# A change to a kernel

A Trainium2 kernel in raw Bass. Each change is traced through the code before it is run; then its result is given, and at the end why.

## The inputs

From the reference program:

~~~python
kernel_name = 'mk_cond_seq_d2_seqx_r4_d69f15'
~~~

The reference program's inputs, by name, type and shape:

~~~text
x: float32 [16, 256, 256]
cond_1024: float32 [16, 256]
condB_cfgscale: float32 [16]
L0_cond_norm_in_w: float32 [256]
L0_cond_pre_w: float32 [256, 256]
L0_cond_harm_w: float32 [256, 16]
L0_cond_harm_b: float32 [256]
L0_cond_style_w: float32 [256, 256]
L0_cond_merge_w: float32 [256, 512]
L0_cond_merge_b: float32 [256]
L0_cond_ffn_w1: float32 [1024, 256]
L0_cond_ffn_b1: float32 [1024]
L0_cond_ffn_w2: float32 [256, 1024]
L0_cond_ffn_b2: float32 [256]
L0_cond_norm_out_w: float32 [256]
L1_cond_W_ada: float32 [256, 256]
L1_cond_b_ada: float32 [256]
L1_cond_ln1_g: float32 [256]
L1_cond_ln1_b: float32 [256]
L1_cond_Wqkv: float32 [3072, 256]
L1_cond_qn_g: float32 [64]
L1_cond_qn_b: float32 [64]
L1_cond_kn_g: float32 [64]
L1_cond_kn_b: float32 [64]
L1_cond_Wout: float32 [256, 1024]
L1_cond_mlp_g: float32 [256]
L1_cond_mlp_b: float32 [256]
L1_cond_Wgate: float32 [8, 256]
L1_cond_fc1s: float32 [8, 1024, 256]
L1_cond_b1s: float32 [8, 1024]
L1_cond_fc2s: float32 [8, 256, 1024]
L1_cond_b2s: float32 [8, 256]
~~~

## The kernel

This version passes the check below. Parts that the changes do not touch are left out, as marked.

~~~python
from contextlib import ExitStack
import numpy as np
import concourse.bass as bass
from concourse import mybir
F32 = mybir.dt.float32
F32R = mybir.dt.float32r
I32 = mybir.dt.int32
U32 = mybir.dt.uint32
ALU = mybir.AluOpType
ACT = mybir.ActivationFunctionType
AX = mybir.AxisListType.X
P = 128
NB, T, D = 16, 256, 256
TT, KT = T // P, D // P
TOKENS = NB * T
# ... lines 16 to 26 left out
def live(b):
    return not isinstance(b, int) or 0 <= b < NB
# ... lines 29 to 46 left out
        self.before = self.base + self.n
# ... lines 48 to 97 left out
def build(nc, a, out):
    top = ExitStack()
    with top:
# ... lines 101 to 108 left out
        x1_rows = nc.dram_tensor("x1_rows", [TOKENS, D], F32).ap()
# ... lines 110 to 126 left out
        norm_sems = sems(mid, "x1_in spread_in spread_out normed_x tr_h out_h a_hi a_lo x1_out")
# ... lines 128 to 133 left out
        first_block(nc, a, exponent, banks, ident, x1_rows, hbias, cols, target_rows, load_attention,
                    (landing, qk_raw, v_raw, center, att_loaded, hi_done, lo_pool), rows_of, sbuf, sems)
        attention(nc, exponent, (landing, o_raw, wgate, hi_done, lo_pool, stored), rows_of, banks, ident, x1_rows, hbias, cols, x2_rows, logit,
# ... lines 137 to 143 left out
def first_block(nc, a, exponent, banks, ident, x1_rows, hbias, cols, target_rows, load_attention, weights, rows_of, sbuf, sems):
    landing, qk_raw, v_raw, center, att_loaded, hi_done, lo_pool = weights
    wq_h, wq_l, x_t, fold, fold_h, fold_l, stats, moment, var_eps, rstd, norm_sems = rows_of
    x1_in, spread_in, spread_out, normed_x, tr_h, out_h, a_hi, a_lo, x1_out = norm_sems
    s = ExitStack()
    with s:
# ... lines 150 to 155 left out
        space, taken = landing[:, :, :].rearrange("p i n -> p (i n)"), 0
        def part(rows, n):
            nonlocal taken
            taken += n
            return space[0:rows, taken - n:taken]
        raw = part(P, 5632)
        cond_t, silu_t, style_w, ada_w = (part(P, KT * n).rearrange("p (k n) -> p k n", k=KT) for n in (NB, NB, D, D))
        harm, harm_w, harm_b = part(16, T), part(16, D), part(P, D)
        trow, tsq, tss, cfg = part(NB, D + 2), part(NB, D), part(NB, 1), part(NB, 1)
        (consts_in, tables_in, biases_in, lo_dve, silu_done, setup_done, hbias_done,
         gate_sum, gate_done, target_sq, target_ready, target_root, row_done, row_out, pre_w_in, merge_w_in, w1_in, w2_in) = sems(
            s, "consts_in tables_in biases_in lo_dve silu_done setup_done hbias_done "
               "gate_sum gate_done target_sq target_ready target_root row_done row_out pre_w_in merge_w_in w1_in w2_in")
        pieces = [(pre_h, pre_l, 0, KT * D, a["pre_w"], KT, pre_w_in), (mrg_h, mrg_l, 512, 2 * KT * D, a["merge_w"], 2 * KT, merge_w_in),
                  (w1_h, w1_l, 1536, KT * F1, a["ffn_w1"], KT, w1_in), (w2_h, w2_l, 3584, F1 // P * D, a["ffn_w2"], F1 // P, w2_in)]
        def load_piece(eng, i):
            _, _, at, n, src, k, arrived = pieces[i]
            eng.dma_start(raw[:, at:at + n].rearrange("p (k n) -> p k n", k=k), src.rearrange("(k p) n -> p k n", p=P)).then_inc(arrived, 16)
        def high_part(eng, i):
            hi, _, at, n, _, _, arrived = pieces[i]
            eng.wait_ge(arrived, 16)
            nc.scalar.activation(hi[:, :, :].rearrange("p k n -> p (k n)"), raw[:, at:at + n], ACT.Copy).then_inc(hi_done, 1)
        def low_part(eng, ops, i):
            hi, lo, at, n, _, _, _ = pieces[i]
            eng.wait_ge(hi_done, i + 1)
            return ops.tensor_tensor(lo[:, :, :].rearrange("p k n -> p (k n)"), raw[:, at:at + n],
                                     hi[:, :, :].rearrange("p k n -> p (k n)").bitcast(F32), ALU.subtract)
        x_again, x_b2, x1 = (sbuf(s, n, [P, TT, D]) for n in ("x_again", "x_b2", "x1"))
        xT = sbuf(s, "xT", [P, KT, T])
        xT_h, xT_l = (sbuf(s, f"xT_{p}", [P, KT, T], F32R) for p in "hl")
        trow_b = sbuf(s, "trow_b", [P, D + 2])
        junk_act, junk = sbuf(s, "junk_act", [P, 2, TT, D]), sbuf(s, "junk", [P, D])
        x_sums, x_root, g_sums, g_root, y_sums, y_root = (sbuf(s, n, [P, TT]) for n in "x_sums x_root g_sums g_root y_sums y_root".split())
        dots, mix, keep = (sbuf(s, n, [P, TT]) for n in ("dots", "mix", "keep"))
        xn = sbuf(s, "xn", [P, TT, D])
        ones = sbuf(s, "ones_row", [1, P])
        xnT = sbuf(s, "xnT", [P, KT, T + 3])
        pair = sbuf(s, "pair", [P, KT, T + 2])
        gf = sbuf(s, "gf", [P, TT, D])
        gfs = sbuf(s, "gfs", [P, TT, D])
        blend = sbuf(s, "blend", [P, TT, D])
        bl_h, bl_l = (sbuf(s, f"bl_{p}", [P, KT, T], F32R) for p in "hl")
        y = sbuf(s, "y", [P, TT, D])
        hn = sbuf(s, "hn", [P, TT, D])
        hT = sbuf(s, "hT", [P, KT, T])
        h_h, h_l = (sbuf(s, f"h_{p}", [P, KT, T], F32R) for p in "hl")
        hid = sbuf(s, "hid", [P, F1 // P, T])
        hid_h, hid_l = (sbuf(s, f"hid_{p}", [P, F1 // P, T], F32R) for p in "hl")
        xn_bank, pre_bank, mrg_bank, out_bank, hn_bank, bl_bank = banks[0], banks[1], banks[2], banks[3], banks[6], banks[7]
        ffn_bank = banks[4:6]
        (exponent_set, x_in, xT_in, row_in, x_squared, x_scaled, x_kept, xn_T, xnT_out, padded, paired, folded, fold_split,
         pre_done, gf_done, gf_squared, dotted, blended, bl_T, bl_hi, bl_lo, xT_hi, xT_lo, mrg_done, y_done, y_squared,
         hn_done, h_T, hT_out, h_split, ffn1_done, gelu_done, hid_hi, hid_lo, ffn2_done, x1_done, x_again_in,
         x_ready, x_rooted, g_ready, g_rooted, y_ready, y_rooted, centered, wq_hi, wv_hi, wq_lo, q_scaled, links) = sems(s, "exponent_set x_in xT_in row_in x_squared x_scaled x_kept xn_T xnT_out padded paired folded fold_split "
                       "pre_done gf_done gf_squared dotted blended bl_T bl_hi bl_lo xT_hi xT_lo mrg_done y_done y_squared "
                       "hn_done h_T hT_out h_split ffn1_done gelu_done hid_hi hid_lo ffn2_done x1_done x_again_in "
                       "x_ready x_rooted g_ready g_rooted y_ready y_rooted centered wq_hi wv_hi wq_lo q_scaled first_links")
        FIRST, LAST = -4, NB
        wq_banks = [banks[i] for i in (0, 1, 2, 6, 0, 1, 2, 6)]
        row_bank = banks[7]
        def at(t, step):
            return isinstance(t, int) and t == step
        def first(b):
            return isinstance(b, int) and b == 0
        def steps(step):
            for t in range(FIRST, LAST + 1):
                step(t)
        with nc.Block() as block:
            @block.sync
            def _(sp):
                def load_x(b):
                    sp.dma_start(x_t[:, :, :], a["x"][bass.ds(b * T, T), :].rearrange("(t p) d -> p t d", p=P)).then_inc(x_in, 16)
                def load_row(b):
                    sp.dma_start(trow_b[:, :], target_rows[bass.ds(b, 1), :].to_broadcast([P, D + 2])).then_inc(row_in, 16)
                load_x(0)
                sp.dma_start(ident[:, :], a["ident"]).then_inc(tables_in, 16)
                sp.dma_start(cols[:, :], a["cols"]).then_inc(tables_in, 16)
                for t, src in ((cond_t, a["cond"].rearrange("(k p) b -> p k b", p=P)),
                               (style_w, a["style_w"].rearrange("(k p) n -> p k n", p=P)), (cfg, a["cfg"]),
                               (harm, a["harm"]), (harm_w, a["harm_w"]), (harm_b, a["harm_b"].unsqueeze(0).to_broadcast([P, D])),
# ... lines 236 to 241 stand in the diff
                        sp.wait_ge(setup_done, 3)
                        sp.wait_ge(gate_sum, 1)
                        sp.wait_ge(hbias_done, 1)
                        load_attention(sp)
                    b = t + 3
                    if live(b) and not at(t, -3):
                        wait(sp, blended, 1, b - 1, 1)
                        load_row(b)
                    b = t
                    if live(b):
                        wait(sp, x_kept, 1, b - 1, 1)
                        sp.dma_start(x_again[:, :, :], a["x"][bass.ds(b * T, T), :].rearrange("(t p) d -> p t d", p=P)).then_inc(x_again_in, 16)
                    b = t + 3
                    if live(b):
                        wait(sp, xT_lo, 1, b - 1, 1)
                        sp.dma_start(xT[:, :, :], a["xT"][bass.ds(b * D, D), :].rearrange("(k p) t -> p k t", p=P)).then_inc(xT_in, 16)
                    if at(t, -3):
                        for tile, src in ((merge_b, a["merge_b"]), (ffn_b2, a["ffn_b2"])):
                            sp.dma_start(tile[:, :], src.unsqueeze(0).to_broadcast([P, D])).then_inc(biases_in, 16)
                        sp.wait_ge(row_done, 1)
                        sp.dma_start(target_rows, trow).then_inc(row_out, 16)
                        sp.wait_ge(row_out, 16)
                    b = t + 5
                    if live(b):
                        wait(sp, x_scaled, 1, b - 1, 1)
                        load_x(b)
                    b = t - 1
                    if live(b):
                        wait(sp, x1_done, 1, b, 1)
                        sp.dma_start(x1_rows[bass.ds(b * T, T), :].rearrange("(t p) d -> p t d", p=P), x1[:, :, :]).then_inc(x1_out, 16)
                    if at(t, NB - 3):
                        sp.wait_ge(x_scaled, NB)
                        sp.wait_ge(x1_out, 16)
                        sp.dma_start(x_t[:, :, :], x1_rows[0:T, :].rearrange("(t p) d -> p t d", p=P)).then_inc(x1_in, 16)
                steps(step)
            @block.tensor
            def _(pe):
                def transposes(bank, src):
                    for k in range(KT):
                        for t in range(TT):
                            last = nc.tensor.transpose(bank[:, k * T + t * P:k * T + (t + 1) * P], src[:, t, k * P:(k + 1) * P], ident[:, :])
                    return last
                def setup_products():
                    pe.wait_ge(consts_in, 16 * 7)
                    for k in range(KT):
                        last = nc.tensor.matmul(banks[3][0:NB, 0:D], cond_t[:, k, :], style_w[:, k, :],
                                                start=(k == 0), stop=(k == KT - 1))
                    last.then_inc(setup_done, 1)
                    for t in range(TT):
                        last = nc.tensor.matmul(banks[4][:, t * D:(t + 1) * D], harm[:, t * P:(t + 1) * P], harm_w, start=True, stop=True)
                    last.then_inc(setup_done, 1)
                def ada_products():
                    pe.wait_ge(silu_done, 1)
                    for m in range(KT):
                        for k in range(KT):
                            last = nc.tensor.matmul(banks[5][:, m * NB:(m + 1) * NB], ada_w[:, k, m * P:(m + 1) * P],
                                                    silu_t[:, k, :], start=(k == 0), stop=(k == KT - 1))
                    last.then_inc(setup_done, 1)
                def pre(b):
                    if first(b):
                        pe.wait_ge(lo_dve, 1)
                    wait(pe, fold_split, 1, b, 1)
                    wait(pe, gf_done, 1, b - 1, 1)
                    for t in range(TT):
                        last = product(nc, pre_bank[:, t * D:(t + 1) * D],
                                       lambda k: (fold_h[:, k, t * P:(t + 1) * P], fold_l[:, k, t * P:(t + 1) * P]),
                                       lambda k: (pre_h[:, k, :], pre_l[:, k, :]), range(KT))
                    last.then_inc(pre_done, 1)
                    if first(b):
                        pe.wait_ge(exponent_set, 2)
                        pe.wait_ge(row_done, 1)
                        nc.tensor.matmul(bl_bank[:, 0:D + 2], ones[:, :], trow[0:1, :], start=True, stop=True).then_inc(setup_done, 1)
                def ffn1(b, g):
                    if first(b):
                        pe.wait_ge(lo_dve, 2)
                        pe.wait_ge(gate_sum, 1)
                        pe.wait_ge(hbias_done, 1)
                    wait(pe, h_split, 1, b, 1)
                    wait(pe, gelu_done, G1, b, g - 1)
                    for m in (2 * g, 2 * g + 1):
# ... lines 322 to 366 left out
                def step(t):
# ... lines 368 to 390 left out
                    if at(t, NB - 1):
                        pe.wait_ge(normed_x, TT)
                        pe.wait_ge(bl_lo, NB)
                        transposes(row_bank, x_t).then_inc(tr_h, 1)
# ... lines 395 to 422 left out
            def _(act):
# ... lines 424 to 440 left out
                def step(t):
# ... lines 442 to 484 left out
                    if live(next_):
                        wait(act, x_in, 16, next_, 16)
                        wait(act, x_rooted, 1, next_ - 1, 1)
                        squares(x_t, junk_act[:, 0, :, :], x_sums).then_inc(x_squared, 1)
# ... lines 489 to 503 left out
                    if at(t, NB - 1):
                        act.wait_ge(tr_h, 1)
# ... lines 506 to 581 left out
            def _(dve):
# ... lines 583 to 594 left out
                def step(t):
# ... lines 596 to 630 left out
                    if at(t, NB - 1):
                        dve.wait_ge(spread_out, 1)
                        for n in range(TT):
                            nc.vector.tensor_scalar(x_t[:, n, :], x_t[:, n, :], moment[:, n, 0:1], rstd[:, n:n + 1], ALU.subtract, ALU.mult).then_inc(normed_x, 1)
# ... lines 635 to 694 left out
                    if live(old):
                        wait(dve, ffn2_done, TT, old, TT)
                        wait(dve, x_kept, 1, old, 1)
                        wait(dve, x1_out, 16, old - 1, 16)
# ... lines 699 to 702 left out
                    if live(next_):
                        wait(dve, x_rooted, 1, next_, 1)
                        wait(dve, xn_T, 1, next_ - 1, 1)
                        for i in range(TT):
                            last = nc.vector.tensor_scalar(xn[:, i, :], x_t[:, i, :], x_root[:, i:i + 1], None, ALU.mult)
                        last.then_inc(x_scaled, 1)
                    if at(t, NB - 2):
                        dve.wait_ge(x1_in, 16)
                        for n in range(TT):
                            last = nc.vector.bn_stats(stats[:, n, :], x_t[:, n, :])
# ... lines 713 to 762 left out
    before = (t, s - 1) if s > 0 else (t - 1, PAIRS - 1)
# ... lines 764 to 778 left out
def attention(nc, exponent, weights, rows_of, banks, ident, x1_rows, hbias, cols, x2_rows, logit, out, a, halves, sbuf, sems):
    landing, o_raw, wgate, wo_hi, wo_lo, (x2_stored, x2n_stored, ew_stored) = weights
    FIRST_HI, FIRST_LO = 4, 1
    wq_h, wq_l, x1, aT, a_h, a_l, stats, moment, var_eps, rstd, norm_sems = rows_of
    x1_in, spread_in, spread_out, normed_x, tr_h, out_h, a_hi, a_lo, x1_out = norm_sems
    s = ExitStack()
    with s:
# ... lines 786 to 796 left out
        qT_h, qT_l, kT_h, kT_l = (sbuf(s, n, [P, 12, T], F32R) for n in ("qT_h", "qT_l", "kT_h", "kT_l"))
# ... lines 798 to 806 left out
        tr, chunk_bank, score_bank, pT_bank, o_bank = banks[0], banks[1:3], banks[3:5], banks[5:7], banks[7]
        (x1_again_in, tr_proj, tr_x2, tr_gates, tr_qk, out_proj, out_x2, out_gates, out_qk,
         qk_hi, qk_lo, chunk_done, chunk_out, summed, rooted, seeded, normed, scored, lowest, exped, inverted, shared, pT_done, pT_act, pT_dve,
         pv_done, o_hi, o_lo, x2_done, ew_piece, out_spread, out_root, out_normed, links) = sems(
            s, "x1_again_in tr_proj tr_x2 tr_gates tr_qk out_proj out_x2 out_gates out_qk "
               "qk_hi qk_lo chunk_done chunk_out summed rooted seeded normed scored lowest exped inverted shared pT_done pT_act pT_dve "
               "pv_done o_hi o_lo x2_done ew_piece out_spread out_root out_normed att_links")
        def first(b):
            return isinstance(b, int) and b == 0
        last_proj = chunk_bank[0], tr
        def proj_bank(b, n):
            return chunk_bank[n] if b < NB - 2 else tr
        def fill_bank(b):
            return score_bank[0] if b >= NB - 2 else tr
        def closing(b):
            return isinstance(b, int) and b == NB - 1
        def o_at(q, its):
            return q + 2 * its if q < 2 else q + 2
        def alone(b, q):
            return (b, q) >= (NB - 2, PAIRS - 2)
        def values_bank(b, q):
            if alone(b, q):
                return (o_bank if q % 2 else chunk_bank[1])[:, 0:T]
            return o_bank[:, q % 2 * T:(q % 2 + 1) * T]
        def result_of(b, q, n):
            return values_bank(b, q) if n == 1 else o_bank[:, :]
        def o_part(o, q, its, n):
            return o[:, o_at(q, its):o_at(q, its) + n, :].rearrange("p k t -> p (k t)")
        def wait_x2(eng, b):
            if closing(b):
                wait(eng, out_proj, TT, b, TT)
            else:
                wait(eng, x2_done, 1, b, 1)
        def block_of(parts, j, its):
            e = QK_ORDER[j]
            part = parts[e % QKC // 2]
            at = 4 + 4 * its if e % 2 else 0
            return part[:, at:at + 4, e // QKC * P:(e // QKC + 1) * P]
        def raw_block(j):
            return raw[:, QK_ORDER[j], :].rearrange("p (m n) -> p m n", m=4)
        drained = {"h": out_h, "x2": out_x2, "gates": out_gates, "qk": out_qk}
        def tr_free(eng, t, name, j):
            at = [f[:2] for f in TR_FILLS].index((name, j))
            while True:
                at -= 1
                if at < 0:
                    at, t = at + len(TR_FILLS), t - 1
                    if isinstance(t, int) and t < -3:
                        return
                n, j, _ = TR_FILLS[at]
                b = t + TR_LAG[n]
                if live(b):
                    eng.wait_ge(drained[n], b * TR_PER[n] + j + 1)
                    return
        def steps(step):
            for t in range(-2, NB + 2):
                step(t, t % 2)
        with nc.Block() as block:
            @block.sync
            def _(sp):
                def piece(tensor, b, odd):
                    return tensor[bass.ds((b - odd) * (P // 8), P // 4), :].rearrange("r (c n) -> (r c) n", n=512)
                def load_piece(b, odd):
                    sp.dma_start(ew_raw[:, :], piece(a[("fc1s", "fc2s")[odd]], b, odd)).then_inc(ew_piece, 16)
                def store_piece(b, odd):
                    wait(sp, ew_piece, 32, b, 32)
                    for n, part in enumerate((ew_h, ew_l)):
                        sp.dma_start(piece(halves[odd * 2 + n], b, odd), part[:, :].bitcast(F32)).then_inc(ew_stored, 16)
                def step(t, odd):
                    if t == -1:
                        sp.wait_ge(x1_out, 16 * NB)
                        load_piece(0, 0)
                    b = t - 2
                    if live(b):
                        wait(sp, out_normed, TT, b, TT)
                        sp.dma_start(x2_rows[bass.ds(b * T, T), :].rearrange("(t p) d -> p t d", p=P), x2n[:, :, :]).then_inc(x2n_stored, 16)
                    b = t - 1
                    if live(b):
                        wait(sp, tr_x2, 1, b - 1, 1)
                        wait(sp, x2_stored, 16, b - 1, 16)
# ... lines 887 to 893 stand in the diff
                        store_piece(t, odd)
                    if live(t) and live(t + 1):
                        load_piece(t + 1, 1 - odd)
                    b = t - 1
                    if live(b):
                        wait_x2(sp, b)
                        sp.dma_start(out[bass.ds(b * T, T), :].rearrange("(t p) d -> p t d", p=P), x2[:, :, :]).then_inc(x2_stored, 16)
                steps(step)
            @block.tensor
            def _(pe):
                def scores(t, s, odd):
                    if s == 0:
                        wait(pe, qk_lo, 8, t, 6)
                    if s == 4:
                        wait(pe, qk_lo, 8, t, 8)
                    wait(pe, exped, H, t, 2 * s)
                    at = s if s < 4 else s + 4 * odd
                    for n in range(TT):
                        for i, (q, k) in enumerate(((qT_h, kT_h), (qT_h, kT_l), (qT_l, kT_h))):
                            for side in range(2):
                                r = slice(side * HD, (side + 1) * HD)
                                mm = nc.tensor.matmul(score_bank[side][:, n * T:(n + 1) * T], q[r, at, n * P:(n + 1) * P],
                                                      k[r, at, :], start=(i == 0), stop=(i == 2))
                                if n == TT - 1 and i == 2:
                                    mm.then_inc(scored, 1)
                def transposes(b, q):
                    wait(pe, pT_act, PAIRS, b, q)
                    wait(pe, pT_dve, PAIRS, b, q)
                    for side in range(2):
                        wait(pe, shared, H, b, 2 * q + side + 1)
                        for m in range(TT):
                            for n in range(TT):
                                last = nc.tensor.transpose(pT_bank[side][:, m * T + n * P:m * T + (n + 1) * P],
                                                           prob[q % 2 * 2 + side][:, n, m * P:(m + 1) * P], ident[:, :])
                        last.then_inc(pT_done, 1)
                def values(b, q, its):
                    wait(pe, pT_act, PAIRS, b, q + 1)
                    wait(pe, pT_dve, PAIRS, b, q + 1)
                    wait(pe, o_lo, PAIRS, b, q - 1 if alone(b, q) else q - q % 2)
                    if (b, q) == (NB - 2, PAIRS - 2):
                        wait(pe, chunk_out, 12, NB - 1, 12)
                    if q == 0:
                        wait(pe, chunk_out, 12, b, 12)
                    for m in range(TT):
                        for side in range(2):
                            h = 2 * q + side
                            last = nc.tensor.matmul(values_bank(b, q)[side * HD:(side + 1) * HD, :], v[its][:, m, h * HD:(h + 1) * HD],
                                                    pT[q % 2 * 2 + side][:, m, :], start=(m == 0), stop=(m == TT - 1))
                    last.then_inc(pv_done, 1)
                def project(b, n, its):
                    wait(pe, o_lo, PAIRS, b, PAIRS)
                    if b < NB - 2:
                        wait(pe, chunk_out, 12, b + 2, 7 + n)
                    else:
                        wait(pe, out_gates, 1, b - 1, 1)
                        wait(pe, out_proj, TT, b, n)
                    if first(b):
                        pe.wait_ge(wo_lo, FIRST_LO + 4)
                    product(nc, proj_bank(b, n)[:, 0:D], lambda k: (o_h[:, o_at(k, its), n * P:(n + 1) * P], o_l[:, o_at(k, its), n * P:(n + 1) * P]),
                            lambda k: (wo_h[:, k, :], wo_l[:, k, :]), range(HW // P)).then_inc(tr_proj, 1)
                def project_last(k, its):
                    wait(pe, o_lo, PAIRS, NB - 1, k + 1)
                    if k == 0:
                        wait(pe, chunk_out, 12, NB - 1, 12)
                        wait(pe, out_proj, TT, NB - 2, TT)
                    for n in range(TT):
                        oh, ol = (o[:, o_at(k, its), n * P:(n + 1) * P] for o in (o_h, o_l))
                        for i, (l, r) in enumerate(((oh, wo_h), (oh, wo_l), (ol, wo_h))):
                            last = nc.tensor.matmul(last_proj[n][:, 0:D], l, r[:, k, :], start=(k == 0 and i == 0),
                                                    stop=(k == PAIRS - 1 and i == 2))
                        if k == PAIRS - 1:
                            last.then_inc(tr_proj, 1)
                def chunk(b, j):
                    n, c = CHUNKS[j]
                    if j == 0:
                        wait(pe, a_hi, 1, b, 1)
                        wait(pe, a_lo, 1, b, 1)
                    wait(pe, chunk_out, 12, b, j - 1)
                    if j in (8, 9):
                        wait(pe, out_proj, TT, b - 2, j - 7)
# ... lines 974 to 977 left out
                def fill(t, i):
# ... lines 979 to 994 left out
                    if name == "h":
# ... lines 996 to 998 left out
                        last.then_inc(tr_h, 1)
# ... lines 1000 to 1028 left out
                        b, q, _ = pair_at(t, s, 1, odd)
                        if live(t):
                            scores(t, s, odd)
                        if live(b):
                            transposes(b, q)
                        fill(t, 2 * s)
                        for c, j in chunks_at(t, s):
                            if live(c):
                                chunk(c, j)
                        if not closing(t):
                            if s in PROJ_PAIRS and live(t - 1):
                                project(t - 1, PROJ_PAIRS.index(s), 1 - odd)
                            fill(t, 2 * s + 1)
                        for b, q, its in values_at(t, s, odd):
                            if live(b):
                                values(b, q, its)
                        if closing(t) and s in PROJ_PAIRS:
                            project(t - 1, PROJ_PAIRS.index(s), 1 - odd)
                        if closing(t) and s >= 4:
                            for k in range(0 if s == 4 else s - 3, s - 2):
                                project_last(k, odd)
                        if closing(t):
                            fill(t, 2 * s + 1)
                steps(step)
            @block.scalar
            def _(act):
                def exps(t, s, sides):
                    for side in sides:
                        at = s % 2 * 2 + side
                        wait(act, lowest, H, t, 2 * s + side + 1)
                        wait(act, pT_done, H, t, 2 * s + side - 3)
                        for n in range(TT):
                            last = nc.scalar.activation(prob[at][:, n, :], score_bank[side][:, n * T:(n + 1) * T], ACT.Exp,
                                                        bias=shift[:, at, n:n + 1], scale=-1.0, accum_out=denom[:, at, n:n + 1])
                        last.then_inc(exped, 1)
                def seeds(b, n):
                    wait(act, rooted, 2 * TT, b, 2 * n + 1)
                    nc.scalar.activation(logs[:, :], ssq[:, n, :], ACT.Ln).then_inc(seeded, 1)
                    wait(act, seeded, 2 * TT, b, 2 * n + 1)
                    wait(act, normed, 8, b - 1, (n + 1) * QKC)
                    nc.scalar.activation(rq[:, n, :], logs[:, :], ACT.Exp, scale=-0.5).then_inc(seeded, 1)
                def empty(b, name, j, its):
                    if name is None or not live(b) or name == "h" and first(b):
                        return
                    if name == "h":
                        wait(act, tr_h, 1, b, 1)
                        wait(act, a_lo, 1, b - 1, 1)
                        for k in range(KT):
                            last = nc.scalar.activation(aT[:, k, :], tr[:, k * T:(k + 1) * T], ACT.Identity,
                                                        bias=hbias[:, k, bass.ds(b, 1)], scale=cols[:, LN1_G + k:LN1_G + k + 1])
                        last.then_inc(out_h, 1)
                    if name == "qk":
                        wait(act, tr_qk, 8, b, j + 1)
                        g = QN_G if QK_ORDER[j] % QKC < 2 else KN_G
                        nc.scalar.activation(raw_block(j), tr[:, :].rearrange("p (m n) -> p m n", m=4), ACT.Identity,
                                             bias=cols[:, g + 1:g + 2], scale=cols[:, g:g + 1]).then_inc(out_qk, 1)
                    if name == "x2":
                        wait(act, tr_x2, 1, b, 1)
                        nc.scalar.activation(x2T[:, :, :].rearrange("p k n -> p (k n)"), fill_bank(b)[:, :], ACT.Copy).then_inc(out_x2, 1)
                    if name == "gates":
                        wait(act, tr_gates, 1, b, 1)
                        nc.scalar.activation(logit[:, bass.ds(b * TT, TT), :], fill_bank(b)[:, 0:TT * E].rearrange("p (n e) -> p n e", n=TT), ACT.Copy).then_inc(out_gates, 1)
                def projected(b, n):
                    wait(act, tr_proj, TT, b, n + 1)
                    wait(act, tr_gates, 1, b - 1, 1)
                    nc.scalar.activation(proj[:, n, :], proj_bank(b, n)[:, 0:D], ACT.Copy).then_inc(out_proj, 1)
                def chunk(b, j, odd):
                    n, c = CHUNKS[j]
                    wait(act, chunk_done, 12, b, j + 1)
                    if c < QKC:
                        e = n * QKC + c
                        wait(act, qk_lo, 8, b - 1, QK_ORDER.index(e) + 1)
                        nc.scalar.activation(raw[:, e, :], chunk_bank[j % 2][:, :], ACT.Copy)
                        wait(act, summed, 8, b, e - 1)
                        nc.scalar.activation(raw_sq[e % 2][:, :], chunk_bank[j % 2][:, :], ACT.Square).then_inc(chunk_out, 1)
                    else:
                        wait(act, pv_done, PAIRS, b - 2, PAIRS)
                        if isinstance(b, int) and b == 1:
                            act.wait_ge(wo_lo, FIRST_LO + 4)
                        nc.scalar.activation(v[1 - odd][:, n, (c - QKC) * 512:(c - QKC + 1) * 512], chunk_bank[j % 2][:, :], ACT.Copy).then_inc(chunk_out, 1)
                def high_parts(t, s, js, odd):
                    for j in js:
                        if live(t + 1) and HIGH_PAIR[j] == s:
                            wait(act, out_qk, 8, t + 1, j + 1)
                            nc.scalar.activation(block_of((qT_h, kT_h), j, 1 - odd), raw_block(j), ACT.Copy).then_inc(qk_hi, 1)
                def step(t, odd):
                    for s in range(PAIRS):
                        if not closing(t) and not closing(t - 1):
                            if s - 1 in PROJ_PAIRS and live(t - 1):
                                projected(t - 1, PROJ_PAIRS.index(s - 1))
                            empty(*fill_at(t, 2 * s - 1), 1 - odd)
                        for b, q, its, n in taken_at(t, s, odd):
                            if live(b):
                                wait(act, pv_done, PAIRS, b, q + n)
                                if q in (0, 2):
                                    wait(act, tr_proj, TT, b - (2 if q == 0 else 1), TT)
                                nc.scalar.activation(o_part(o_h, q, its, n), result_of(b, q, n), ACT.Copy).then_inc(o_hi, n)
                        if closing(t) or closing(t - 1):
                            empty(*fill_at(t, 2 * s - 1), 1 - odd)
                        for n in range(TT):
                            if live(t + 1) and s == SEED_PAIR[n]:
                                seeds(t + 1, n)
                        late = t == LAST_NEAR[0] and s == PAIRS - 1
                        if live(t):
                            exps(t, s, (0,))
                        if not late:
                            empty(*fill_at(t, 2 * s), 1 - odd)
                        if live(t):
                            exps(t, s, (1,))
                        b, q, _ = pair_at(t, s, 1, odd)
                        if live(b):
                            wait(act, pT_done, H, b, 2 * q + 1)
                            wait(act, pv_done, PAIRS, b, q - 1)
                            nc.scalar.activation(pT[q % 2 * 2][:, :, :].rearrange("p m n -> p (m n)"), pT_bank[0][:, :], ACT.Copy).then_inc(pT_act, 1)
                        high_parts(t, s, range(7 if late else 8), odd)
                        if late:
                            empty(*fill_at(t, 2 * s), 1 - odd)
                            high_parts(t, s, (7,), odd)
                        for c, j in chunks_at(t, s):
                            if live(c):
                                chunk(c, j, odd)
                        if closing(t) and s in PROJ_PAIRS:
                            projected(t - 1, PROJ_PAIRS.index(s))
                        for q in range(4):
                            if t == -1 and s == WOUT_HIGH_PAIR[q]:
                                nc.scalar.activation(flat(wo_h[:, :, :])[:, q * 512:(q + 1) * 512], flat(o_raw)[:, q * 512:(q + 1) * 512], ACT.Copy).then_inc(wo_hi, 1)
                        if live(t) and s == PIECE_PAIRS[0]:
                            wait(act, ew_piece, 32, t, 16)
                            wait(act, ew_stored, 32, t - 1, 32)
                            nc.scalar.activation(ew_h[:, :], ew_raw[:, :], ACT.Copy).then_inc(ew_piece, 8)
                steps(step)
            @block.gpsimd
            def _(pool):
                def norm(b, i):
                    for n in range(TT):
                        c = i - NORM_SLOT[n]
                        if live(b) and 0 <= c < QKC:
                            if c == 0:
                                wait(pool, rooted, 2 * TT, b, 2 * n + 2)
                            e = QK_ORDER[n * QKC + c]
                            part, c = raw[:, e, :].rearrange("p (h d) -> p h d", h=8), e % QKC
                            nc.gpsimd.tensor_tensor(part, part, rq[:, n, c * 8:(c + 1) * 8].unsqueeze(2).to_broadcast([P, 8, HD]), ALU.mult).then_inc(normed, 1)
                def low_parts(b, odd, s, place):
                    for j in range(8):
                        if live(b) and LOW_PLACE[j] == (s, place):
                            wait(pool, qk_hi, 8, b, j + 1)
                            nc.gpsimd.tensor_tensor(block_of((qT_l, kT_l), j, 1 - odd), raw_block(j),
                                                    block_of((qT_h, kT_h), j, 1 - odd).bitcast(F32), ALU.subtract).then_inc(qk_lo, 1)
                def divide(t, s, side):
                    at = s % 2 * 2 + side
                    wait(pool, inverted, H, t, 2 * s + side + 1)
                    nc.gpsimd.tensor_tensor(prob[at][:, :, :], prob[at][:, :, :], share[:, at, :].unsqueeze(2).to_broadcast([P, TT, T]),
                                            ALU.mult).then_inc(shared, 1)
                def step(t, odd):
                    far, new, old = t + 2, t + 1, t - 1
                    for s in range(PAIRS):
                        norm(new, 2 * s)
                        if not first(new):
                            low_parts(new, odd, s, 0)
                        if live(t - 2) and s == OUT_ROOT_PAIR:
                            wait(pool, out_spread, 1, t - 2, 1)
                            nc.gpsimd.tensor_tensor(out_rstd[:, :], out_var[:, :], exponent[:, :].to_broadcast([P, TT]), ALU.pow).then_inc(out_root, 1)
                        if live(t + 3) and s == ROOT_PAIR:
                            wait(pool, spread_in, 1, t + 3, 1)
                            nc.gpsimd.tensor_tensor(rstd[:, :], var_eps[:, :], exponent[:, :].to_broadcast([P, TT]), ALU.pow).then_inc(spread_out, 1)
                        if live(old) and not closing(old) and s == X2_PAIR:
# ... lines 1195 to 1210 left out
            def _(dve):
                link = Links(dve, links)
                def chains(t, i, spot):
# ... lines 1214 to 1230 left out
                    if live(next_) and 0 <= k < TT:
                        wait(dve, x1_in, 16, next_, 16)
# ... lines 1233 to 1845 left out
~~~

## The check

Each version is built for the chip and then run in the instruction-level simulator with its race detector on. The run must end, and the outputs must be finite and agree with the reference within bounds. A version can fail by a data race, a semaphore race, a deadlock, NaN or inf, wrong values, a read of memory that it has not written, or a refusal by the build. The simulator fills memory that was never written with NaN and refuses most reads of bytes that still belong to an earlier tile.

## Change 1, to the kernel above

~~~diff
--- before.py
+++ after.py
@@ -236,6 +236,10 @@
                                (ada_w, a["W_ada"].rearrange("(k p) n -> p k n", p=P))):
                     sp.dma_start(t, src).then_inc(consts_in, 16)
                 def step(t):
+                    if at(t, NB):
+                        sp.wait_ge(tr_h, 1)
+                        sp.wait_ge(x1_out, 32)
+                        sp.dma_start(x_t[:, :, :], x1_rows[T:2 * T, :].rearrange("(t p) d -> p t d", p=P)).then_inc(x1_in, 16)
                     if at(t, 1):
                         sp.wait_ge(lo_pool, 1)
                         sp.wait_ge(lo_dve, 3)
@@ -887,7 +891,7 @@
                         wait(sp, out_normed, TT, b - 1, TT)
                         sp.dma_start(x2[:, :, :], x1_rows[bass.ds(b * T, T), :].rearrange("(t p) d -> p t d", p=P)).then_inc(x1_again_in, 16)
                     b = t + 3
-                    if live(b):
+                    if live(b) and b > 1:
                         wait(sp, tr_h, 1, b - 1, 1)
                         sp.dma_start(x1[:, :, :], x1_rows[bass.ds(b * T, T), :].rearrange("(t p) d -> p t d", p=P)).then_inc(x1_in, 16)
                     if live(t):
~~~

### Trace

1. The hunks.
- Hunk 1 (first_block, sync queue): at step t = NB = 16 it adds `wait_ge(tr_h, 1)`, `wait_ge(x1_out, 32)` and a DMA of `x1_rows[T:2*T]` (rows 256 to 511, batch 1) into `x_t`, adding 16 to `x1_in`.
- Hunk 2 (attention, sync queue): the reload into `x1` for b = t + 3 now needs `b > 1`. Steps run t = -2..17, so b = 1 at t = -2 is dropped together with its `wait(sp, tr_h, 1, 0, 1)`. Loads for b = 2..15 remain.

2. Are `x_t` and `x1` one buffer? `rows_of` unpacks as `wq_h, wq_l, x_t, ...` in first_block and `wq_h, wq_l, x1, ...` in attention. Same position, same tile of shape [P, TT, D]. The moved DMA has the same source rows and the same destination, issued from the same engine. The step t = 16 is reached, since `range(FIRST, LAST + 1)` ends at LAST = NB.

3. The helper `wait(eng, sem, per, b, n)` is left out; its uses (`wait(sp, x1_done, 1, b, 1)`, `wait(act, x_in, 16, next_, 16)`) fit a threshold of per·b + n. The dropped wait is then `tr_h >= 1`, which equals the new one.

4. Can the new waits be met, or do they close a cycle? `tr_h` reaches 1 from PE at t = 15: `transposes(row_bank, x_t).then_inc(tr_h, 1)`, after `normed_x >= 2` and `bl_lo >= 16`. `normed_x` comes from DVE at t = 15, following `bn_stats` at t = 14, which needs `x1_in >= 16` from the SP load at t = 13. What SP still issues after the new block at t = 16: `b = t + 3`, `b = t`, `b = t + 5` are not live; only the store for b = 15 remains. No producer of `tr_h` depends on that last store in the printed lines. `x1_out >= 32` needs the stores of b = 0, 1, issued at t = 1, 2. No deadlock arises.

5. Write-after-read on `x_t`: are all readers done? DVE `bn_stats` (t = 14) and the in-place `tensor_scalar` (t = 15) precede `normed_x`, which PE awaits before the transposes. The increment sits on the last transpose, and the Trainium skill, "TensorE: Matmul & The Clock Gate", states that matmuls complete in program order. The ACT `squares(x_t, ...)` and DVE `xn` readers were closed by `sp.wait_ge(x_scaled, NB)` at t = 13. The earlier DMA write at t = 13 is ordered through `x1_in >= 16`, DVE, PE, `tr_h`. This side holds.

6. Read-after-write on `x1_rows[256:512]`: does `x1_out >= 32` mean store 1 has landed? Increments come from the store at b = t − 1, 16 each. The Trainium skill, "DMA: Bandwidth & Descriptors", warns that two DMAs in flight on one semaphore can fill each other's count. Here stores are serialized: `wait(dve, x1_out, 16, old - 1, 16)` precedes `x1_done` for `old`, and SP awaits `x1_done` before the store. Store 2 is issued only after DVE saw 32; store 14 only after 224. So 32 is made exactly by stores 0 and 1, as 16 at t = 13 is made by store 0. The lines incrementing `x1_done` (699 to 702) are left out.

7. Semaphore `x1_in`: can different increments meet one wait? Values: 16 after the t = 13 load, 32 after the moved load, 48 after b = 2. The wait `dve.wait_ge(x1_in, 16)` at t = 14 must be passed before the second increment: the new DMA follows `tr_h >= 1`, which follows `normed_x`, which DVE raises after that wait. In attention, `wait(dve, x1_in, 16, 1, 16)` asks for 32, unchanged. The b = 2 load at t = -1 awaits `wait(sp, tr_h, 1, 1, 1)`, that is `tr_h >= 2`, from the "h" fill of batch 1, whose normalised input follows DVE's wait for 32. Only one load is in flight at a time; totals stay 16 per batch, 256 at the end.

8. Neighbours. The store of b = 15 right after reads first_block's own `x1` tile and writes rows 3840 to 4095, disjoint from rows 256 to 511 and from `x_t`. Does any first_block instruction at t = 15 or 16 touch `x_t` afterwards? Printed users with `next_` are not live that late, since `load_x(15)` occurs at t = 10 and `x_scaled` reached 16 by t = 13. The ACT lines after `act.wait_ge(tr_h, 1)` are left out; that wait guards the transposed PSUM bank. A DMA in flight across the block end targets a tile allocated outside first_block's stack, so no freed bytes are written, and DVE's wait for 32 covers it.

9. Forecast. No deadlock, space change or illegal operand was found. The riskiest new access is the DMA write into `x_t` while PE could still read it, closed by `sp.wait_ge(tr_h, 1)`; the DRAM read is closed by `sp.wait_ge(x1_out, 32)` over serialized stores. The version should pass.

Verdict before the run: it passes the check (chance of passing: 88 in 100).

### Result

The version failed with a data race.

~~~text
RaceCondition: Single-core race (core 0)
WRITE(kT_h) without proper synchronization with prior op READ(x1) that updates x1_out to 256, but this WRITE only waited on x1_out >= 240. The prior op is SDMA packets on HWDGE queue of SP (qSPDynamicHW) engines 0,1,2,3,4,5,6,7,8,9,10,11,12,13,14,15 (#97 on engine 0).
Prior Instruction I-236 :  SP DMACopy wait:S[x1_done]>=16 out=[dt.float32@x1_rows_set+983040:[[256, 128], [32768, 2], [1, 256]]] in=[dt.float32@x1_set:[[512, 128], [256, 2], [1, 256]]] queue=qSPDynamicHW mode=Copy oob_is_err=True cce_op=AluOpType.bypass single_packet=False ant_dge_precooked=True  update:S[x1_out]+=16
Current Instruction I-13140 : ACT Activation wait:S[out_qk]>=3 out=[dt.float32r@kT_h_set:[[3072, 128], [256, 4], [1, 128]]] in=[dt.float32@landing_set+1024:[[8192, 128], [1, 512]], 0, 1, 0] func=ActivationFunctionType.Copy  update:S[qk_hi]++1
~~~

## Trying a fix

The message pairs an ACT copy into `kT_h` (I-13140, `qk_hi`) with the SP store reading first_block's `x1` (I-236, `x1_done` >= 16): batch 15, whose completion takes `x1_out` to 256. The writer's known count is 240, which DVE's `wait(dve, x1_out, 16, old - 1, 16)` supplies for `old` = 15. Before the change, the batch 1 load followed this store on the SP rings, where a later packet's write follows an earlier packet's read. DVE's `x1_in` >= 32 therefore also proved that the store had read `x1`. Hunk 1 issues the load before the store and hunk 2 drops the later one, so that proof is gone. SP's own wait for 256 does not order ACT. DVE must wait for 256 where it takes batch 1; this restores the proof at its old place and keeps the load early.

~~~diff
--- before.py
+++ after.py
@@ -1235,4 +1235,6 @@
                     if live(next_) and 0 <= k < TT:
                         wait(dve, x1_in, 16, next_, 16)
+                        if next_ == 1:
+                            dve.wait_ge(x1_out, 16 * NB)
                         link.note(nc.vector.bn_stats(stats[:, k, :], x1[:, k, :]))
                     k -= TT + 1
~~~

The wait for `x1_out` >= 256 covers the last store's read directly, and work ordered behind DVE's batch 1 wait inherits it as before. The count is final: 16 stores of 16, with no later increment. The store and the SP waits ahead of it (`tr_h` >= 1, `x1_out` >= 32) need only first_block's own work, so no cycle should arise. The risk is that the path from this wait to the `kT_h` write runs through left-out lines; the passing kernel likely relied on it. Chance of passing: 91 in 100.

The patched version passed the check.

The run confirms that the wait for `x1_out` >= 256 at DVE's batch 1 entry orders the pair for the race detector; the patched version was not run on a chip. It cures the fault and keeps both hunks. "DVE must wait for 256" is too strong: a wait on ACT before the first `kT_h` copy would order this pair too. The path from DVE to ACT rests on left-out lines.

## Why change 1 failed

The rule is in the Trainium skill, "DMA: Bandwidth & Descriptors": within one queue of one SDMA engine, a later descriptor's completion means that an earlier one has finished reading. Both DMAs span 128 partitions, so both use 16 engines. With DVE's wait for that later load, this order protected the last store's read of `x1` from the `kT_h` copy before the change. On a chip nothing else shown orders the pair in the failing version, so a late store could write `kT_h` data into batch 15 of `x1_rows` (not run).

The trace in hindsight. Step 8 went wrong. It noted "The store of b = 15 right after reads first_block's own `x1` tile" and compared that store only with the new DMA's rows and with `x_t`. Its closing line, "no freed bytes are written", covered the moved load alone. It never asked whether the last store had finished reading before attention reused the bytes.

Step 2's "issued from the same engine" overlooked that the load and the store had swapped places on the SP queue. Step 3 compared only the explicit waits. Step 9 took the write into `x_t` for the riskiest point and forecast a pass, because the source tile of the last store was missing from its list.

The printed code showed the risk. `x1` of first_block and `kT_h` are both `sbuf(s, ...)` tiles of successive stacks. In the failing version the only printed wait for 256, `sp.wait_ge(x1_out, 16 * NB)`, holds SP alone, from `t == -1`. Which tiles overlap could not be computed from the printed lines, but the lost order could be seen. The counts in steps 4 to 7 recount correctly.

To carry over. When a DMA moves ahead of another DMA on the same queue, list what its completion used to imply about that other DMA's reads. Where that source tile is rewritten, or freed at the end of a phase, check that the next writers of its bytes are ordered after those reads. The full count of the reading DMA gives that order, and so does the full count of a later DMA on the same queue that uses the same engines.
